# A change to a kernel

A Trainium2 kernel in Tile for eight cores. Each change is traced through the code before it is run; then its result is given, and at the end why.

## The reference

~~~python
import numpy as np
import jax
import jax.numpy as jnp
def _softmax(x, axis=-1):
    return jax.nn.softmax(x, axis=axis)
def _gelu(x):
    return jax.nn.gelu(x, approximate=True)
def _silu(x):
    return jax.nn.silu(x)
def _sigmoid(x):
    return jax.nn.sigmoid(x)
def _layernorm(x, axis=-1, eps=1e-05):
    m = jnp.mean(x, axis=axis, keepdims=True)
    v = jnp.var(x, axis=axis, keepdims=True)
    return (x - m) / jnp.sqrt(v + eps)
def _scatter_add(tgt, idx, src, axis=0):
    return tgt.at[idx].add(src)
def _segment_sum(src, seg, n):
    return jax.ops.segment_sum(src, seg, n)
kernel_name = 'mk_macaron_d1_jaxref_r8_813a41'
def setup_float32(seed: int=0):
    np.random.seed(seed)
    _w = jnp.asarray
    def _L0_attn_setup():
        import jax, jax.numpy as jnp
        import numpy as np
        HIDDEN = 128
        HEADS = 16
        HEAD_DIM = HIDDEN // HEADS
        B, S = (4, 256)
        key = jax.random.key(0)
        ks = jax.random.split(key, 10)
        scale = 1.0 / np.sqrt(HIDDEN)
        def lin(k):
            return jax.random.uniform(k, (HIDDEN, HIDDEN), jnp.float32, -scale, scale)
        return {'x': jax.random.normal(ks[0], (B, S, HIDDEN), jnp.float32), 'Wq': lin(ks[1]), 'bq': jnp.zeros((HIDDEN,), jnp.float32), 'Wk': lin(ks[2]), 'bk': jnp.zeros((HIDDEN,), jnp.float32), 'Wv': lin(ks[3]), 'bv': jnp.zeros((HIDDEN,), jnp.float32), 'Wo': lin(ks[4]), 'bo': jnp.zeros((HIDDEN,), jnp.float32), 'head_mask': jnp.ones((HEADS,), jnp.float32)}
    _L0_attn_in = _L0_attn_setup()
    def _L0_ffn_setup():
        import jax, jax.numpy as jnp
        import numpy as np
        B, S, D = (1, 256, 128)
        E, K, F = (8, 2, 176)
        NS = 2
        SCALE = 2.5
        def _swiglu_mlp(x, wg, wu, wd):
            return jax.nn.silu(x @ wg) * (x @ wu) @ wd
        key = jax.random.key(0)
        ks = jax.random.split(key, 8)
        s = 0.02
        return {'hidden_states': jax.random.normal(ks[0], (B, S, D), jnp.float32), 'gate_w': jax.random.normal(ks[1], (E, D), jnp.float32) * s, 'w_gate': jax.random.normal(ks[2], (E, D, F), jnp.float32) * s, 'w_up': jax.random.normal(ks[3], (E, D, F), jnp.float32) * s, 'w_down': jax.random.normal(ks[4], (E, F, D), jnp.float32) * s, 'sw_gate': jax.random.normal(ks[5], (D, F * NS), jnp.float32) * s, 'sw_up': jax.random.normal(ks[6], (D, F * NS), jnp.float32) * s, 'sw_down': jax.random.normal(ks[7], (F * NS, D), jnp.float32) * s}
    _L0_ffn_in = _L0_ffn_setup()
    _d = {'L0_attn_x': _L0_attn_in['x'], 'L0_attn_Wq': _L0_attn_in['Wq'], 'L0_attn_bq': _L0_attn_in['bq'], 'L0_attn_Wk': _L0_attn_in['Wk'], 'L0_attn_bk': _L0_attn_in['bk'], 'L0_attn_Wv': _L0_attn_in['Wv'], 'L0_attn_bv': _L0_attn_in['bv'], 'L0_attn_Wo': _L0_attn_in['Wo'], 'L0_attn_bo': _L0_attn_in['bo'], 'L0_attn_head_mask': _L0_attn_in['head_mask'], 'L0_ffn_gate_w': _L0_ffn_in['gate_w'], 'L0_ffn_w_gate': _L0_ffn_in['w_gate'], 'L0_ffn_w_up': _L0_ffn_in['w_up'], 'L0_ffn_w_down': _L0_ffn_in['w_down'], 'L0_ffn_sw_gate': _L0_ffn_in['sw_gate'], 'L0_ffn_sw_up': _L0_ffn_in['sw_up'], 'L0_ffn_sw_down': _L0_ffn_in['sw_down']}
    _x0 = _d['L0_attn_x']
    _d['L0_attn_x'] = jax.random.normal(jax.random.fold_in(jax.random.key(0), 1), (16, 512, 128), dtype=_x0.dtype)
    del _x0
    return _d
def reference_float32(L0_attn_x, L0_attn_Wq, L0_attn_bq, L0_attn_Wk, L0_attn_bk, L0_attn_Wv, L0_attn_bv, L0_attn_Wo, L0_attn_bo, L0_attn_head_mask, L0_ffn_gate_w, L0_ffn_w_gate, L0_ffn_w_up, L0_ffn_w_down, L0_ffn_sw_gate, L0_ffn_sw_up, L0_ffn_sw_down):
    def _L0_attn_ref(x, Wq, bq, Wk, bk, Wv, bv, Wo, bo, head_mask):
        import jax, jax.numpy as jnp
        import numpy as np
        HIDDEN = 128
        HEADS = 16
        HEAD_DIM = HIDDEN // HEADS
        B, S = (4, 256)
        b, s, _ = x.shape
        q = (x @ Wq.T + bq).reshape(b, s, HEADS, HEAD_DIM)
        k = (x @ Wk.T + bk).reshape(b, s, HEADS, HEAD_DIM)
        v = (x @ Wv.T + bv).reshape(b, s, HEADS, HEAD_DIM)
        attn = jnp.einsum('bqhd,bkhd->bhqk', q, k) / np.sqrt(HEAD_DIM).astype(np.float32)
        attn = jax.nn.softmax(attn, axis=-1)
        attn = attn * head_mask[None, :, None, None]
        out = jnp.einsum('bhqk,bkhd->bqhd', attn, v).reshape(b, s, HIDDEN)
        return out @ Wo.T + bo
    def _L0_ffn_ref(hidden_states, gate_w, w_gate, w_up, w_down, sw_gate, sw_up, sw_down):
        import jax, jax.numpy as jnp
        import numpy as np
        B, S, D = (1, 256, 128)
        E, K, F = (8, 2, 176)
        NS = 2
        SCALE = 2.5
        def _swiglu_mlp(x, wg, wu, wd):
            return jax.nn.silu(x @ wg) * (x @ wu) @ wd
        identity = hidden_states
        x = hidden_states.reshape(-1, hidden_states.shape[-1])
        T = x.shape[0]
        logits = x.astype(jnp.float32) @ gate_w.astype(jnp.float32).T
        scores = jax.nn.softmax(logits, axis=-1)
        topk_w, topk_i = jax.lax.top_k(scores, K)
        topk_w = topk_w / (topk_w.sum(-1, keepdims=True) + 1e-20) * SCALE
        combine = jnp.zeros((T, E), jnp.float32).at[jnp.arange(T)[:, None], topk_i].set(topk_w)
        g = jax.nn.silu(jnp.einsum('td,edf->etf', x, w_gate)) * jnp.einsum('td,edf->etf', x, w_up)
        expert_out = jnp.einsum('etf,efd->etd', g, w_down)
        y = jnp.einsum('te,etd->td', combine, expert_out).astype(x.dtype)
        y = y.reshape(identity.shape)
        return y + _swiglu_mlp(identity, sw_gate, sw_up, sw_down)
    x = L0_attn_x
    x = x + 0.5 * _L0_ffn_ref(_layernorm(x, axis=-1), L0_ffn_gate_w, L0_ffn_w_gate, L0_ffn_w_up, L0_ffn_w_down, L0_ffn_sw_gate, L0_ffn_sw_up, L0_ffn_sw_down)
    x = x + _L0_attn_ref(_layernorm(x, axis=-1), L0_attn_Wq, L0_attn_bq, L0_attn_Wk, L0_attn_bk, L0_attn_Wv, L0_attn_bv, L0_attn_Wo, L0_attn_bo, L0_attn_head_mask)
    x = x + 0.5 * _L0_ffn_ref(_layernorm(x, axis=-1), L0_ffn_gate_w, L0_ffn_w_gate, L0_ffn_w_up, L0_ffn_w_down, L0_ffn_sw_gate, L0_ffn_sw_up, L0_ffn_sw_down)
    return x
_drawn_inputs = setup_float32
def setup_float32(seed=0):
    import zlib
    import numpy as np
    out = dict(_drawn_inputs(seed))
    spreads = {'L0_attn_bq': (0.0, 0.8),
     'L0_attn_bk': (0.0, 0.8),
     'L0_attn_bv': (0.0, 0.1),
     'L0_attn_bo': (0.0, 0.1)}
    factors = {'L0_attn_Wq': 5.166,
     'L0_attn_Wk': 5.061,
     'L0_attn_Wv': 3.099,
     'L0_ffn_gate_w': 5.436,
     'L0_ffn_w_gate': 4.739,
     'L0_ffn_w_up': 4.699,
     'L0_ffn_w_down': 4.7,
     'L0_ffn_sw_gate': 5.903,
     'L0_ffn_sw_up': 5.89,
     'L0_ffn_sw_down': 5.904}
    for name, (base, spread) in spreads.items():
        noise = np.random.default_rng([zlib.crc32(name.encode()), seed]).standard_normal(out[name].shape)
        drawn = base * np.exp(spread * noise) if base else spread * noise
        out[name] = jnp.asarray(drawn.astype(out[name].dtype))
    for name, factor in factors.items():
        out[name] = (out[name] * factor).astype(out[name].dtype)
    return out
def setup_inputs():
    return {k: jnp.asarray(v).astype(jnp.bfloat16) for k, v in setup_float32(0).items()}
def reference(**inputs):
    out = reference_float32(**{k: v.astype(jnp.float32) for k, v in inputs.items()})
    return jax.tree.map(lambda v: v.astype(jnp.bfloat16), out)
~~~

## The kernel

This version passes the check below.

~~~python
import concourse.bass as bass
import concourse.tile as tile
from concourse import mybir
from concourse.masks import make_identity
BF = mybir.dt.bfloat16
HF = mybir.dt.float16
F32 = mybir.dt.float32
ACT = mybir.ActivationFunctionType
OP = mybir.AluOpType
AX = mybir.AxisListType
ET = mybir.EngineType
NB = 2
T = 512
NT = 4
D = 128
E = 8
F = 176
NR = 11
NS = 3
SF = 352
NC = NR + NS
Q = 256
SCALE = 8 ** -0.5
KAPPA = 7.1
RC_MIN, RC_MAX = 1e-34, 1e28
CHUNKS = [NR, NR + 1, NR + 2] + list(range(NR))
def input_shard_spec():
    return {"L0_attn_x": (("core_a", "core_b", "hbm"), None, None)}
class K:
    pass
def run(gen):
    for _ in gen:
        pass
class Fill:
    def __init__(self, rate):
        self.rate, self.credit, self.now, self.chains = rate, 0.0, 0, []
        self.hurry = False
        self.late, self.last = [], []
    def flush(self):
        late, self.late, self.last = self.late + self.last, [], []
        for f in late:
            f()
    def add(self, gen, front=False, want=None):
        c = K()
        c.gen, c.last = gen, self.now if want is None else self.now - 9
        c.want = next(gen, None) if want is None else want
        if c.want is not None:
            self.chains.insert(0, c) if front else self.chains.append(c)
    def step(self):
        self.now += 1
        self.credit = min(self.credit + self.rate, max(2.0, self.rate))
        self.bank, self.pair = False, 0
        for light in (True, False):
            for c in list(self.chains):
                self.serve(c, light)
    def serve(self, c, light):
        while c.want is not None:
            flags, wait = c.want
            wait = min(wait, 1) if self.hurry and "h" not in flags else wait
            need = 2 * flags.count("p") + flags.count("h")
            if (light and need) or self.pair + need > 2 or self.now - c.last < wait:
                return
            if ("a" in flags and self.bank) or ("h" in flags and self.credit < 1.0):
                return
            self.bank = self.bank or "a" in flags
            self.pair += need
            self.credit -= "h" in flags
            c.last = self.now
            c.want = next(c.gen, None)
        self.chains.remove(c)
    def drain(self, between=lambda: None, more=lambda: False):
        self.hurry, self.credit = True, -self.rate
        while more() or any(c.want[1] == 0 for c in self.chains):
            self.step()
            between()
            self.flush()
        self.hurry = False
def load_weights(s):
    nc, tc, ins, cp = s.nc, s.tc, s.ins, s.const
    s.xin = [cp.tile([128, NT, D], BF, name=f"xin{b}") for b in range(NB)]
    def load_x(b):
        nc.sync.dma_start(out=s.xin[b][:], in_=ins["L0_attn_x"][b].rearrange("(p t) d -> p t d", t=NT))
    def load(eng, name, shape, src, dt=BF):
        t = cp.tile(shape, dt, name=name)
        eng.dma_start(out=t[:], in_=src)
        return t
    load_x(0)
    s.gw = load(nc.scalar, "gw", [E, D], ins["L0_ffn_gate_w"][:, :])
    s.swg = cp.tile([128, NS * 128], BF, name="swg")
    s.swu = cp.tile([128, NS * 128], BF, name="swu")
    s.swd = cp.tile([128, NS, D], BF, name="swd")
    nc.scalar.dma_start(out=s.swg[:, 0:SF], in_=ins["L0_ffn_sw_gate"][:, :])
    nc.sync.dma_start(out=s.swu[:, 0:SF], in_=ins["L0_ffn_sw_up"][:, :])
    s.wg = load(nc.scalar, "wg", [128, E, F], ins["L0_ffn_w_gate"].rearrange("e d f -> d e f"))
    s.wu = load(nc.sync, "wu", [128, E, F], ins["L0_ffn_w_up"].rearrange("e d f -> d e f"))
    s.raw = {n: load(nc.sync, "raw" + n, [128, 128], ins["L0_attn_" + n][:, :]) for n in ("Wk", "Wq", "Wv", "Wo")}
    s.wd = load(nc.sync, "wd", [128, NR, D], ins["L0_ffn_w_down"].rearrange("e (r j) d -> (e r) j d", j=NR))
    nc.sync.dma_start(out=s.swd[:, 0:2, :], in_=ins["L0_ffn_sw_down"][0:256, :].rearrange("(c p) d -> p c d", p=128))
    nc.sync.dma_start(out=s.swd[0:96, 2, :], in_=ins["L0_ffn_sw_down"][256:352, :])
    load_x(1)
    def col(name, n):
        return load(nc.sync, name + "_c", [n, 1], ins["L0_attn_" + name].rearrange("(p o) -> p o", o=1))
    s.bq_b, s.bk_b, s.bv_b = col("bq", 128), col("bk", 128), col("bv", 128)
    s.hm_b = col("head_mask", 16)
    s.bo_b = load(nc.sync, "bo_r", [1, 128], ins["L0_attn_bo"].rearrange("(o d) -> o d", o=1))
    s.identh = cp.tile([128, 128], HF, name="identh")
    make_identity(nc, s.identh[:])
    s.ident = cp.tile([128, 128], BF, name="ident")
    nc.vector.tensor_copy(s.ident[:], s.identh[:])
    s.mhalf = cp.tile([128, NT], F32, name="mhalf")
    nc.vector.memset(s.mhalf[:], -0.5)
    s.tb = cp.tile([128, E], F32, name="tb")
    for e in range(E):
        nc.vector.memset(s.tb[:, e:e + 1], -1e-5 * e)
    s.onesq = cp.tile([128, 128], BF, name="onesq")
    nc.vector.memset(s.onesq[:], 1.0)
    s.zero = cp.tile([128, T], BF, name="zero")
    nc.vector.memset(s.zero[:], 0.0)
    nc.vector.memset(s.swg[:, SF:], 0.0)
    nc.vector.memset(s.swu[:, SF:], 0.0)
    nc.vector.memset(s.swd[96:128, 2, :], 0.0)
    s.kc = [[cp.tile([128, T], HF, name=f"kc{b}_{i}") for i in range(2)] for b in range(NB)]
    s.qm = [[cp.tile([128, 4, T], HF, name=f"qm{b}_{g}") for g in range(4)] for b in range(NB)]
    s.base = cp.tile([128, T], HF, name="qbase")
    s.vp = [cp.tile([128, NT, 16, 32], HF, name=f"vp{b}") for b in range(NB)]
    nc.vector.memset(s.vp[0][:], 0.0)
    nc.vector.memset(s.vp[0][:, :, :, 8:9], 1.0)
    warm(s, 9)
    ps = s.acc([128, 512], BF, "wT_ps")
    nc.tensor.transpose(ps[:, 0:E], s.gw[:], s.ident[0:E, 0:E])
    s.gwT = cp.tile([128, E], BF, name="gwT")
    nc.vector.tensor_copy(s.gwT[:], ps[:, 0:E])
def warm(s, n, pool=None):
    po = s.po.tile([128, T], F32, name="po") if pool is None else s.gu.tile([128, T], F32, name="gu")
    for _ in range(n):
        s.nc.tensor.matmul(po[:], s.onesq[:], s.zero[:], start=True, stop=True)
def clear_pads(s):
    nc, cp = s.nc, s.const
    s.own = cp.tile([128, 16], F32, name="own")
    nc.gpsimd.memset(s.own[:], 1.0)
    nc.gpsimd.affine_select(out=s.own[:], in_=s.own[:], pattern=[[-8, 16]], compare_op=OP.is_ge,
                            fill=0.0, base=0, channel_multiplier=1)
    nc.gpsimd.affine_select(out=s.own[:], in_=s.own[:], pattern=[[8, 16]], compare_op=OP.is_ge,
                            fill=0.0, base=7, channel_multiplier=-1)
    s.selh = cp.tile([16, 128], BF, name="selh")
    nc.gpsimd.memset(s.selh[:], 1.0)
    nc.gpsimd.affine_select(out=s.selh[:], in_=s.selh[:], pattern=[[1, 128]], compare_op=OP.is_ge,
                            fill=0.0, base=0, channel_multiplier=-8)
    nc.gpsimd.affine_select(out=s.selh[:], in_=s.selh[:], pattern=[[-1, 128]], compare_op=OP.is_ge,
                            fill=0.0, base=7, channel_multiplier=8)
    s.wsq = cp.tile([128, 2, 128], BF, name="wsq")
    for i, n in enumerate(("Wk", "Wq")):
        nc.gpsimd.tensor_tensor(s.wsq[:, i, :], s.raw[n][:], s.raw[n][:], OP.mult)
    for b in range(NB):
        for i in range(2):
            nc.gpsimd.memset(s.kc[b][i][64:128, :], 1.0)
    nc.gpsimd.memset(s.vp[1][:], 0.0)
    nc.gpsimd.memset(s.vp[1][:, :, :, 8:9], 1.0)
def attn_weights(s):
    nc, cp, raw = s.nc, s.const, s.raw
    ps = s.acc([128, 4, 128], BF, "wT_ps")
    for i, n in enumerate(("Wk", "Wq", "Wv", "Wo")):
        nc.tensor.transpose(ps[:, i, :], raw[n][:], s.ident[:])
    yield
    wall = cp.tile([128, 4, 128], BF, name="wall")
    nc.vector.tensor_copy(wall[:], ps[:])
    s.wT = {n: wall[:, i, :] for i, n in enumerate(("Wk", "Wq", "Wv", "Wo"))}
    yield
    pw = s.acc([128, 512], F32, "ws_ps")
    nc.tensor.matmul(pw[:, 0:256], s.onesq[:], s.wsq[:].rearrange("p a b -> p (a b)"), start=True, stop=True)
    yield
    w2 = cp.tile([128, 2], F32, name="w2")
    nc.vector.tensor_reduce(w2[:], pw[:, 0:256].rearrange("p (a b) -> p a b", a=2), AX.X, OP.add)
    pr = cp.tile([128, 1], F32, name="w2p")
    nc.vector.tensor_scalar(pr[:], w2[:, 0:1], w2[:, 1:2], None, OP.mult)
    sh = cp.tile([128, 1], F32, name="shf")
    nc.gpsimd.tensor_tensor(sh[:], pr[:], s.mhalf[:, 0:1], OP.pow)
    s.bias = {}
    for n, b in (("bk", s.bk_b), ("bq", s.bq_b)):
        s.bias[n] = cp.tile([128, 1], F32, name=n + "_f")
        nc.vector.tensor_copy(s.bias[n][:], b[:])
    yield
    shift = cp.tile([128, 1], F32, name="shift")
    nc.vector.tensor_scalar(shift[:], sh[:], pr[:], -KAPPA / 128 / SCALE, OP.mult, OP.mult)
    nc.vector.tensor_scalar(s.base[:], s.identh[:, 64:65].to_broadcast([128, T]), shift[:], None, OP.mult)
    for b in range(NB):
        for g in range(4):
            nc.sync.dma_start(out=s.qm[b][g][:], in_=s.base[:].unsqueeze(1).to_broadcast([128, 4, T]))
    s.bvr = cp.tile([128, 128], BF, name="bvr")
    nc.vector.tensor_copy(s.bvr[:], s.bv_b[:].to_broadcast([128, 128]))
    yield
def out_weights(s):
    nc, cp = s.nc, s.const
    yield "a", 2
    pm = s.acc([128, 512], F32, "wm_ps")
    nc.tensor.matmul(pm[:, 0:1], s.selh[:], s.hm_b[:], start=True, stop=True)
    hm = cp.tile([128, 1], F32, name="hm")
    nc.vector.tensor_copy(hm[:], pm[:, 0:1])
    s.woT = cp.tile([128, 128], BF, name="woT")
    nc.vector.tensor_scalar(s.woT[:], s.wT["Wo"], hm[:], None, OP.mult)
    yield "a", 2
    pb = s.acc([128, 512], F32, "wb_ps")
    nc.tensor.matmul(pb[:, 0:128], s.bvr[:], s.woT[:], start=True, stop=False)
    nc.tensor.matmul(pb[:, 0:128], s.onesq[0:1, :], s.bo_b[:], start=False, stop=True)
    s.bfin = cp.tile([128, 128], F32, name="bfin")
    nc.vector.tensor_copy(s.bfin[:], pb[:, 0:128])
def norm_pair(s, x, t0, xn):
    nc = s.nc
    st = s.work.tile([128, 2, 6], F32, name="ln_st")
    mv = s.work.tile([128, 2, 2], F32, name="ln_mv")
    rs = s.work.tile([128, 2], F32, name="ln_rs")
    for t in range(2):
        nc.vector.bn_stats(st[:, t, :], x[:, t0 + t, :])
    for t in range(2):
        nc.vector.bn_aggr(mv[:, t, :], st[:, t, :])
    nc.vector.tensor_scalar(rs[:], mv[:, :, 1], 1e-5, None, OP.add)
    p = nc.gpsimd.tensor_tensor(rs[:], rs[:], s.mhalf[:, 0:2], OP.pow)
    def apply():
        for t in range(2):
            nc.vector.tensor_scalar(xn[:, t0 + t, :], x[:, t0 + t, :], mv[:, t, 0:1], rs[:, t:t + 1],
                                    OP.subtract, OP.mult)
    return p, apply
def norm_pieces(s, x, xn):
    yield "l", 0
    _, apply = norm_pair(s, x, 0, xn)
    yield "l", 2
    apply()
def layernorm(s, x, nt):
    xn = s.work.tile([128, NT, D], HF, name="ln_xn")
    parts = [norm_pair(s, x, t0, xn) for t0 in range(0, nt, 2)]
    for _, apply in parts:
        apply()
    return xn, parts[-1][0]
def flip(s, xn, nt, out):
    nc = s.nc
    ps = s.acc([128, NT, 128], HF, "tr_ps")
    for t in range(nt):
        nc.tensor.transpose(ps[:, t, :], xn[:, t, :], s.identh[:])
    return lambda: nc.vector.tensor_copy(out, ps[:, 0:nt, :].rearrange("p a b -> p (a b)"))
def logits(s, xT, nt):
    nc = s.nc
    sh = [128, nt, E]
    def tl(name, shape, dt=F32):
        return s.work.tile([128, NT] + shape, dt, name=name)[:, 0:nt]
    pl = s.acc([128, NT, E], F32, "rt_ps")[:, 0:nt]
    for t in range(nt):
        nc.tensor.matmul(pl[:, t, :], xT[:, 128 * t:128 * t + 128], s.gwT[:], start=True, stop=True)
    def rest():
        lg = tl("rt_lg", [E])
        nc.vector.tensor_tensor(lg, pl, s.tb[:].unsqueeze(1).to_broadcast(sh), OP.add)
        top = tl("rt_top", [8])
        for t in range(nt):
            nc.vector.max(top[:, t, :], lg[:, t, :])
        dl = tl("rt_dl", [E])
        nc.vector.tensor_tensor(dl, lg, top[:, :, 0:1].to_broadcast(sh), OP.subtract)
        mk = tl("rt_mk", [E])
        nc.vector.tensor_tensor(mk, lg, top[:, :, 1:2].to_broadcast(sh), OP.is_ge)
        return dl, mk
    return rest
def combine(s, dl, mk, nt):
    nc = s.nc
    sh = [128, nt, E]
    def tl(name, shape, dt=F32):
        return s.work.tile([128, NT] + shape, dt, name=name)[:, 0:nt]
    ex = tl("rt_ex", [E])
    nc.scalar.activation(ex, dl, ACT.Exp)
    def rest():
        return _combine(s, ex, mk, nt, tl, sh)
    return rest
def _combine(s, ex, mk, nt, tl, sh):
    nc = s.nc
    em = tl("rt_em", [E])
    nc.vector.tensor_tensor(em, ex, mk, OP.mult)
    s12 = tl("rt_s12", [])
    nc.vector.tensor_reduce(s12, em, AX.X, OP.add)
    z = tl("rt_z", [])
    nc.vector.tensor_reduce(z, ex, AX.X, OP.add)
    dn = tl("rt_dn", [])
    nc.vector.scalar_tensor_tensor(dn, z, 1e-20, s12, OP.mult, OP.add)
    rc = tl("rt_rc", [])
    nc.vector.reciprocal(rc, dn)
    cw = tl("rt_cw", [E])
    nc.vector.scalar_tensor_tensor(cw, em, 2.5, rc.unsqueeze(2).to_broadcast(sh), OP.mult, OP.mult)
    cr = tl("rt_cr", [E, 16], HF)
    nc.gpsimd.tensor_copy(cr, cw.unsqueeze(3).to_broadcast([128, nt, E, 16]))
    return cr
def spread(s, cr, nt, pc):
    nc = s.nc
    for t in range(nt):
        nc.tensor.matmul(pc[:, 128 * t:128 * t + 128], cr[:, t].rearrange("p e r -> p (e r)"), s.identh[:],
                         start=True, stop=True)
    return pc
def gate_up(s, c, xT, pg, pu):
    nc = s.nc
    wgv = s.wg[:].rearrange("d e (r j) -> d j (e r)", j=NR)
    wuv = s.wu[:].rearrange("d e (r j) -> d j (e r)", j=NR)
    lg = wgv[:, c] if c < NR else s.swg[:, 128 * (c - NR):128 * (c - NR) + 128]
    lu = wuv[:, c] if c < NR else s.swu[:, 128 * (c - NR):128 * (c - NR) + 128]
    nc.tensor.matmul(pg, lg, xT, start=True, stop=True)
    nc.tensor.matmul(pu, lu, xT, start=True, stop=True)
def down(s, h, t, py):
    nc = s.nc
    for k, c in enumerate(CHUNKS):
        lw = s.wd[:, c, :] if c < NR else s.swd[:, c - NR, :]
        nc.tensor.matmul(py, h[:, c, 128 * t:128 * t + 128], lw, start=k == 0, stop=k == NC - 1)
def ffn_fill(s, x, out):
    nc, w = s.nc, s.work
    n = 256
    xn = w.tile([128, 2, D], HF, name="ln_xn2")
    yield from norm_pieces(s, x, xn)
    yield "a", 1
    xT = w.tile([128, n], HF, name="ffn_xT")
    s.fill.late.append(flip(s, xn, 2, xT[:]))
    yield "a", 1
    lg, cr = [], []
    rest = logits(s, xT, 2)
    s.fill.late.append(lambda: lg.extend(rest()))
    yield "l", 1
    weigh = combine(s, *lg, 2)
    s.fill.late.append(lambda: cr.append(weigh()))
    h = s.hid.tile([128, NC, n], HF, name="ffn_h")
    cb = None
    held = []
    for k, c in enumerate(CHUNKS):
        if k == 5:
            yield "a", 1
            cb = w.tile([128, n], HF, name="ffn_cb")
            pc = spread(s, cr[0], 2, s.acc([128, T], F32, "rc_ps"))
            s.fill.late.append(lambda: nc.vector.tensor_copy(cb[:], pc[:, 0:n]))
        yield "h", 0
        gu = s.gu.tile([128, 2, n], F32, name="gu")
        gate_up(s, c, xT[:], gu[:, 0], gu[:, 1])
        a = w.tile([128, n], HF, name="ffn_a", bufs=4)
        def rest(gu=gu, a=a):
            th = w.tile([128, n], HF, name="ffn_th", bufs=4)
            nc.scalar.activation(th[:], gu[:, 0], ACT.Tanh, scale=0.5)
            nc.vector.scalar_tensor_tensor(a[:], th[:], 1.0, gu[:, 0], OP.add, OP.mult)
        def last(c=c, gu=gu, a=a, cb=cb):
            nc.vector.tensor_tensor(h[:, c], a[:], gu[:, 1], OP.mult)
            if c < NR:
                held.append(c)
            if cb is not None:
                for c2 in held:
                    nc.gpsimd.tensor_tensor(h[:, c2], h[:, c2], cb[:, 0:n], OP.mult)
                held.clear()
        s.fill.late.append(rest)
        s.fill.last.append(last)
    for t in range(2):
        yield "h", 3 - 2 * t
        py = s.gu.tile([128, 2, n], F32, name="gu")
        down(s, h, t, py[:, 0, 0:D])
        def last(t=t, py=py):
            nc.vector.scalar_tensor_tensor(out[:, t, :], py[:, 0, 0:D], 0.25, x[:, t, :], OP.mult, OP.add)
        s.fill.late.append(last)
def ffn_head(s, x, nt, head):
    xn = s.work.tile([128, nt, D], HF, name="ffh_xn")
    yield from norm_pieces(s, x, xn)
    yield "a", 1
    xT = s.work.tile([128, T], HF, name="ffw_xT")
    s.fill.late.append(flip(s, xn, nt, xT[:, 0:128 * nt]))
    yield "a", 1
    rest = logits(s, xT[:, 0:128 * nt], nt)
    s.fill.late.append(lambda: head.extend((xT, *rest())))
def ffn_wide(s, x, out, nt, head=None):
    nc, w = s.nc, s.work
    n = 128 * nt
    per = T // n
    first = head is None
    if first:
        xn, p = layernorm(s, x, nt)
        with s.tc.issue_after(p.ins):
            clear_pads(s)
        xT = w.tile([128, T], HF, name="ffw_xT")[:, 0:n]
        flip(s, xn, nt, xT)()
        dl, mk = logits(s, xT, nt)()
    else:
        xT, dl, mk = head[0][:, 0:n], head[1], head[2]
    h = s.hid.tile([128, NC, n], HF, name=f"ffw_h{nt}", bufs=1)
    groups = [CHUNKS[i:i + per] for i in range(0, NC, per)]
    if per == 2:
        groups = [[11, 12], [13]] + [[2 * i, 2 * i + 1] for i in range(5)] + [[10]]
    ps = {}
    def mm(gi):
        g = groups[gi]
        m = len(g) * n
        if gi % 3 == 2:
            pg, pu = (s.gu.tile([128, T], F32, name="gu")[:, 0:m] for _ in range(2))
        else:
            pt = s.sp.tile([128, 2, T], F32, name="sp")
            pg, pu = pt[:, 0, 0:m], pt[:, 1, 0:m]
        for k, c in enumerate(g):
            gate_up(s, c, xT, pg[:, k * n:(k + 1) * n], pu[:, k * n:(k + 1) * n])
        ps[gi] = pg, pu
    for gi in range(3):
        mm(gi)
    if first:
        warm(s, 3)
    cr = cb = pc = None
    held, py, done = [], [], 0
    def add_down(gi):
        if not py:
            py.append(s.po.tile([128, nt, D], F32, name="po"))
            keep(True)
        for c in groups[gi]:
            lw = s.wd[:, c, :] if c < NR else s.swd[:, c - NR, :]
            for t in range(nt):
                nc.tensor.matmul(py[0][:, t, :], h[:, c, 128 * t:128 * t + 128], lw,
                                 start=False, stop=c == groups[-1][-1] and t == nt - 1)
    def keep(start=False):
        nc.tensor.matmul(py[0][:].rearrange("p t d -> p (t d)"), s.onesq[:], s.zero[:, 0:n], start=start, stop=False)
    for gi, g in enumerate(groups):
        m = len(g) * n
        pg, pu = ps.pop(gi)
        a = w.tile([128, T], HF, name="ffw_a", bufs=3)
        c0 = g[0]
        hv = h[:, c0:c0 + len(g), :]
        av, uv = (v.rearrange("p (k n) -> p k n", n=n) for v in (a[:, 0:m], pu))
        if not first and gi == 0:
            cr = combine(s, dl, mk, nt)()
        if first and gi == 0:
            th = w.tile([128, T], HF, name="ffw_th", bufs=3)
            nc.scalar.activation(th[:, 0:m], pg, ACT.Tanh, scale=0.5)
            nc.vector.scalar_tensor_tensor(a[:, 0:m], th[:, 0:m], 1.0, pg, OP.add, OP.mult)
            nc.vector.scalar_tensor_tensor(hv, av, 0.5, uv, OP.mult, OP.mult)
            cr = combine(s, dl, mk, nt)()
        else:
            nc.scalar.activation(a[:, 0:m], pg, ACT.Silu)
            if gi % 2 == 0:
                us = w.tile([128, T], HF, name="ffw_u", bufs=3)
                nc.scalar.copy(us[:, 0:m], pu)
                uv = us[:, 0:m].rearrange("p (k n) -> p k n", n=n)
            nc.vector.tensor_tensor(hv, av, uv, OP.mult)
        if gi == 3:
            pc = spread(s, cr, nt, s.po.tile([128, T], F32, name="po"))
        if gi == 4:
            cb = w.tile([128, T], HF, name="rt_cb")
            nc.scalar.copy(cb[:, 0:n], pc[:, 0:n])
        if gi + 3 < len(groups):
            mm(gi + 3)
        if cb is not None:
            while done <= gi - 3:
                add_down(done)
                done += 1
        if not first and 0 < done:
            keep()
        if c0 < NR:
            held.append((gi, hv, len(g)))
        if cb is not None:
            for i, hv2, lg in held:
                eng = nc.vector if i % 3 == 1 or i > len(groups) - 5 else nc.gpsimd
                eng.tensor_tensor(hv2, hv2, cb[:, 0:n].unsqueeze(1).to_broadcast([128, lg, n]), OP.mult)
            held = []
        yield
    for gi in range(done, len(groups)):
        add_down(gi)
    if first:
        warm(s, 14, s.gu)
    for t in range(nt):
        nc.vector.scalar_tensor_tensor(out[:, t, :], py[0][:, t, :], 0.5, x[:, t, :], OP.mult, OP.add)
        yield
def residual(s, b, x):
    s.nc.gpsimd.tensor_tensor(s.xb[b][:], x, s.bfin[:].unsqueeze(1).to_broadcast([128, NT, D]), OP.add)
def values(s, b, half, xT):
    nc = s.nc
    pv = s.acc([128, 2, 128], F32, "v_ps")
    for t in range(2):
        nc.tensor.matmul(pv[:, t, :], xT[:, 128 * t:128 * t + 128], s.wT["Wv"], start=True, stop=True)
    s.fill.late.append(lambda: nc.vector.tensor_copy(s.vp[b][:, 2 * half:2 * half + 2, :, 0:8],
                                                     pv[:].rearrange("p t (h d) -> p t h d", d=8)))
def scatter(s, b, k, q, cols, first=False):
    nc = s.nc
    for i in range(first, 2):
        nc.sync.dma_start(out=s.kc[b][i][0:64, cols], in_=k[64 * i:64 * i + 64, :])
    for h in range(4 * first, 16):
        r = 8 * (h % 8)
        nc.sync.dma_start(out=s.qm[b][h // 4][r:r + 8, h % 4, cols], in_=q[8 * h:8 * h + 8, :])
def qkv_first(s, xn, busy):
    nc = s.nc
    xT, q, k = (s.work.tile([128, T], HF, name=n, bufs=1) for n in ("at_xT", "at_q", "at_k"))
    cols = [slice(0, Q), slice(Q, T)]
    def project(half):
        c = cols[half]
        gu = s.gu.tile([128, 2, Q], F32, name="gu")
        for i, n in enumerate(("Wk", "Wq")):
            nc.tensor.matmul(gu[:, i, :], s.wT[n], xT[:, c], start=True, stop=True)
        if half:
            nc.vector.tensor_scalar(s.kc[0][0][0:64, c], gu[0:64, 0, :], s.bias["bk"][0:64, :], None, OP.add)
        else:
            nc.scalar.activation(s.kc[0][0][0:64, c], gu[0:64, 0, :], ACT.Identity, bias=s.bias["bk"][0:64, :])
        def rest():
            nc.vector.tensor_scalar(q[:, c], gu[:, 1, :], s.bias["bq"][:], None, OP.add)
            if not half:
                group(c)
            nc.scalar.activation(k[64:128, c], gu[64:128, 0, :], ACT.Identity, bias=s.bias["bk"][64:128, :])
            scatter(s, 0, k[:, c], q[:, c], c, True)
        return rest
    def group(c):
        for h in range(4):
            nc.vector.tensor_scalar(s.qm[0][0][0:32, h, c], q[0:32, c], s.own[0:32, h:h + 1], None, OP.mult)
    first = flip(s, xn[:, 0:2, :], 2, xT[:, cols[0]])
    warm(s, 2)
    first()
    rest = project(0)
    second = flip(s, xn[:, 2:4, :], 2, xT[:, cols[1]])
    warm(s, 10)
    rest()
    second()
    busy()
    yield "h", 0
    s.fill.late.append(project(1))
    yield "a", 1
    values(s, 0, 0, xT[:, cols[0]])
    yield "a", 1
    values(s, 0, 1, xT[:, cols[1]])
    yield "l", 1
    group(cols[1])
def qkv_second(s, b, half, x):
    nc, w = s.nc, s.work
    cols = slice(256 * half, 256 * half + 256)
    xs = x[:, 2 * half:2 * half + 2, :]
    xn = w.tile([128, 2, D], HF, name="ln_xn2")
    yield from norm_pieces(s, xs, xn)
    yield "a", 1
    xT = w.tile([128, 256], HF, name="at_xT2")
    s.fill.late.append(flip(s, xn, 2, xT[:]))
    yield "h", 1
    gu = s.gu.tile([128, 2, 256], F32, name="gu")
    kq = w.tile([128, 2, 256], HF, name="at_kq")
    for i, n in enumerate("kq"):
        nc.tensor.matmul(gu[:, i, :], s.wT["W" + n], xT[:], start=True, stop=True)
    def rest():
        for i, n in enumerate("kq"):
            nc.vector.tensor_scalar(kq[:, i, :], gu[:, i, :], s.bias["b" + n][:], None, OP.add)
        scatter(s, b, kq[:, 0, :], kq[:, 1, :], cols)
        s.loaded.add((b, half))
    s.fill.late.append(rest)
    yield "a", 1
    values(s, b, half, xT)
    yield "l", 2
    nc.gpsimd.tensor_tensor(s.xb[b][:, 2 * half:2 * half + 2, :], xs,
                            s.bfin[:].unsqueeze(1).to_broadcast([128, 2, D]), OP.add)
def head_out(s, b, qh, g, og, at):
    nc = s.nc
    yield "a", 2
    pt2 = s.acc([128, 2, 4, 32], BF, "tr_ps")
    for t in range(2):
        nc.tensor.transpose(pt2[:, t].rearrange("p j r -> p (j r)"), og[:, 128 * t:128 * t + 128], s.ident[:])
    def rest():
        rc = s.rcs[b][qh][:, g]
        nc.vector.reciprocal(rc, pt2[:, :, :, 8])
        nc.vector.tensor_tensor(at[:].rearrange("p t (g j d) -> p g t j d", g=4, d=8)[:, g],
                                pt2[:, :, :, 0:8], rc.unsqueeze(3).to_broadcast([128, 2, 4, 8]), OP.mult)
    s.fill.late.append(rest)
def project(s, b, qh, at, out):
    nc = s.nc
    yield "a", 1
    pa = s.acc([128, 2, 128], HF, "tr_ps")
    for t in range(2):
        nc.tensor.transpose(pa[:, t, :], at[:, t, :], s.identh[:])
    aT = s.work.tile([128, Q], HF, name="at_aT")
    s.fill.late.append(lambda: nc.vector.tensor_copy(aT[:], pa[:].rearrange("p a b -> p (a b)")))
    yield "a", 1
    pw = s.acc([128, 2, 128], F32, "wo_ps")
    for t in range(2):
        nc.tensor.matmul(pw[:, t, :], aT[:, 128 * t:128 * t + 128], s.woT[:], start=True, stop=True)
    s.fill.late.append(lambda: nc.vector.tensor_tensor(out, pw[:], s.xb[b][:, 2 * qh:2 * qh + 2, :], OP.add))
def chain(*gens):
    for g in gens:
        yield from g
def call(f, *args):
    yield "l", 1
    f(*args)
def attend(s, fill, x2, ready):
    nc = s.nc
    tiles = [(b, qh, g, kp2, jp) for b in range(NB) for qh in range(2) for g in range(4)
             for kp2 in range(2) for jp in range(2)]
    sps, pts = {}, {}
    st = K()
    def qk(i):
        b, qh, g, kp2, jp = tiles[i]
        qs = slice(Q * qh, Q * qh + Q)
        assert b == 0 or {(b, 0), (b, 1)} <= s.loaded, i
        sp = s.sp.tile([128, 2, 2, Q], F32, name="sp")
        for k in range(2):
            ks = slice(128 * (2 * kp2 + k), 128 * (2 * kp2 + k) + 128)
            nc.tensor.matmul(sp[:, k], s.kc[b][g // 2][:, ks], s.qm[b][g][:, 2 * jp:2 * jp + 2, qs],
                             start=True, stop=True)
        sps[i] = sp
    def ex(i):
        pts[i] = s.pp.tile([128, 2, 2, Q], BF, name="pt")
        nc.scalar.activation(pts[i][:], sps.pop(i)[:], ACT.Exp, scale=SCALE)
    def pv(i):
        b, qh, g, kp2, jp = tiles[i]
        if kp2 == 0:
            st.po = s.po.tile([128, Q], F32, name="po")
            if g == 0:
                st.at = s.work.tile([128, 2, 128], HF, name="at_at")
        for k in range(2):
            kt = 2 * kp2 + k
            for j in range(4):
                nc.tensor.matmul(st.po[32 * j:32 * j + 32, :], s.vp[b][:, kt, 4 * g + j, :],
                                 pts[i - 1 + j // 2][:, k, j % 2, :], start=kt == 0, stop=kt == NT - 1)
        pts.pop(i)
        pts.pop(i - 1)
        if kp2 == 1:
            og = s.work.tile([128, Q], BF, name="at_og")
            nc.vector.tensor_copy(og[:], st.po[:])
            c = head_out(s, b, qh, g, og, st.at)
            if g == 3:
                c = chain(c, project(s, b, qh, st.at, x2[b][qh][:]), ready(b, qh))
            fill.add(c, front=g < 3)
    qk(0)
    for i in range(len(tiles)):
        if i + 1 < len(tiles):
            qk(i + 1)
        ex(i)
        fill.flush()
        if i >= 2 and i % 2 == 0:
            pv(i - 1)
        fill.step()
    pv(len(tiles) - 1)
def extremes(s, b, qh):
    i = 2 * b + qh
    r = s.rcs[b][qh][:].rearrange("p g t j -> p (g t j)")
    s.nc.vector.tensor_reduce(s.ext[:, 0, i:i + 1], r, AX.X, OP.max)
    s.nc.vector.tensor_reduce(s.ext[:, 1, i:i + 1], r, AX.X, OP.min)
def shift_flag(s):
    nc, tc = s.nc, s.tc
    w = s.work
    ext = s.ext
    bad = w.tile([128, 8], BF, name="fl_bad")
    nc.vector.tensor_scalar(bad[:, 0:4], ext[:, 0, :], RC_MAX, None, OP.is_gt)
    nc.vector.tensor_scalar(bad[:, 4:8], ext[:, 1, :], RC_MIN, None, OP.is_lt)
    ps = s.po.tile([128, 8], F32, name="po")
    nc.tensor.matmul(ps[:], s.onesq[:], bad[:], start=True, stop=True)
    mine = s.state.tile([128, 8], BF, name="fl_mine")
    nc.vector.tensor_copy(mine[:], ps[:])
    every = s.state.tile([128, 8, 8], BF, name="fl_every")
    with tc.collective(replica_groups=[list(range(8))], shared_outs=[every[:]], sems=1) as cc:
        (recv,) = cc.sems
        inc = cc.remote_dma_broadcast_einops(every[:], mine[:], remote_sem=recv, repeat="R p f -> S p R f")
        cc.wait_inc(recv, inc, acquire=[every[:]])
    tot = w.tile([1, 1], F32, name="fl_tot")
    nc.vector.tensor_reduce(tot[:], every[0:1].rearrange("p r f -> p (r f)"), AX.X, OP.max)
    cnt = s.state.tile([1, 1], mybir.dt.int32, name="fl_cnt")
    nc.vector.tensor_copy(cnt[:], tot[:])
    s.cnt = cnt
def attention_max(s, b, qh, out):
    nc = s.nc
    w = s.work
    vp = s.vp[b]
    at = w.tile([128, 2, 128], HF, name="at_at")
    for t in range(2):
        q0 = Q * qh + 128 * t
        for hd in range(16):
            sp = s.sp.tile([128, T], F32, name="sp")
            nc.tensor.matmul(sp[:], s.qm[b][hd // 4][:, hd % 4, q0:q0 + 128], s.kc[b][hd // 8][:], start=True, stop=True)
            mx = w.tile([128, 1], F32, name="am_mx")
            nc.vector.tensor_reduce(mx[:], sp[:], AX.X, OP.max)
            ng = w.tile([128, 1], F32, name="am_ng")
            nc.vector.tensor_scalar(ng[:], mx[:], -SCALE, None, OP.mult)
            p = w.tile([128, T], BF, name="am_p")
            den = w.tile([128, 1], F32, name="am_den")
            nc.scalar.activation(p[:], sp[:], ACT.Exp, bias=ng[:], scale=SCALE, accum_out=den[:])
            tp = s.acc([128, NT, 128], BF, "tr_ps")
            for kt in range(NT):
                nc.tensor.transpose(tp[:, kt, :], p[:, 128 * kt:128 * kt + 128], s.ident[:])
            pT = w.tile([128, NT, 128], BF, name="am_pT")
            nc.vector.tensor_copy(pT[:], tp[:])
            po = s.po.tile([128, 8], F32, name="po")
            for kt in range(NT):
                nc.tensor.matmul(po[:], pT[:, kt, :], vp[:, kt, hd, 0:8], start=kt == 0, stop=kt == NT - 1)
            rc = w.tile([128, 1], F32, name="am_rc")
            nc.vector.reciprocal(rc[:], den[:])
            nc.vector.tensor_scalar(at[:, t, 8 * hd:8 * hd + 8], po[:], rc[:], None, OP.mult)
    s.fill = Fill(1.0)
    s.fill.add(project(s, b, qh, at, out))
    s.fill.drain(more=lambda: s.fill.chains)
def send(s, b, qh):
    nc, tc = s.nc, s.tc
    ev = s.state.tile([128, 8, 2 * D], BF, name=f"ev_{b}_{qh}")
    with tc.collective(replica_groups=[list(range(8))], shared_outs=[ev[:]], sems=1) as cc:
        (recv,) = cc.sems
        inc = cc.remote_dma_broadcast_einops(
            ev[:], s.x3[b][qh][:].rearrange("p t d -> p (t d)"), remote_sem=recv, repeat="R p f -> S p R f")
        cc.wait_inc(recv, inc, acquire=[ev[:]])
    ov = s.outs[0].rearrange("(r b) (p h t) d -> b h p r (t d)", b=NB, h=2, t=2)
    nc.sync.dma_start(out=ov[b, qh], in_=ev[:])
def kernel(tc, ins, outs):
    nc = tc.nc
    s = K()
    s.nc, s.tc, s.ins, s.outs = nc, tc, ins, outs
    s.loaded = set()
    with (
        tc.sbuf_pool(name="const", bufs=1) as const,
        tc.sbuf_pool(name="state", bufs=1) as state,
        tc.sbuf_pool(name="work", bufs=3) as work,
        tc.sbuf_pool(name="hid", bufs=3) as hid,
        tc.sbuf_pool(name="pp", bufs=5) as pp,
        tc.psum_pool(name="spool", bufs=2) as sp,
        tc.psum_pool(name="gupool", bufs=3) as gu,
        tc.psum_pool(name="popool", bufs=1) as po,
    ):
        s.const, s.state, s.work, s.hid, s.pp, s.sp, s.gu, s.po = const, state, work, hid, pp, sp, gu, po
        def acc(shape, dt, name):
            return gu.tile(shape, dt, name=name, tag="gu")
        s.acc = acc
        load_weights(s)
        x1 = [state.tile([128, NT, D], F32, name=f"x1_{b}") for b in range(NB)]
        s.rcs = [[state.tile([128, 4, 2, 4], F32, name=f"rc_{b}_{q}") for q in range(2)] for b in range(NB)]
        s.xb = [state.tile([128, NT, D], F32, name=f"xb_{b}") for b in range(NB)]
        x2 = [[state.tile([128, 2, D], F32, name=f"x2_{b}_{q}") for q in range(2)] for b in range(NB)]
        s.x3 = [[state.tile([128, 2, D], BF, name=f"x3_{b}_{q}") for q in range(2)] for b in range(NB)]
        s.ext = state.tile([128, 2, 4], F32, name="fl_ext")
        def ffn1(b, half):
            sl = slice(2 * half, 2 * half + 2)
            return ffn_fill(s, s.xin[b][:, sl, :], x1[b][:, sl, :])
        def ffn2(b, q):
            return chain(ffn_fill(s, x2[b][q][:], s.x3[b][q][:]), call(send, s, b, q))
        halves = [ffn1(1, half) for half in range(2)]
        wants = [next(h) for h in halves]
        s.fill = fill = Fill(2.0)
        def half_done(half):
            if half:
                fill.rate = 1.5
            fill.add(qkv_second(s, 1, half, x1[1][:]), front=True)
        with tc.manual_schedule(engines={ET.PE, ET.Activation, ET.DVE, ET.Pool}):
            wide = ffn_wide(s, s.xin[0][:], x1[0][:], NT)
            prep = attn_weights(s)
            for gi in range(NC):
                next(wide)
                if gi in (0, 1, 5, 6, 7):
                    next(prep, None)
                if gi in (6, 9, 10, 11):
                    wants[0] = next(halves[0])
                if gi in (8, 12):
                    wants[1] = next(halves[1])
                fill.flush()
            run(prep)
            fill.add(chain(halves[0], call(half_done, 0)), want=wants[0])
            fill.step()
            weigh, *late = fill.late
            fill.late = []
            xn = work.tile([128, NT, D], HF, name="ln_xn")
            next(wide)
            next(wide)
            apply0 = norm_pair(s, x1[0], 0, xn)[1]
            next(wide)
            next(wide)
            apply1 = norm_pair(s, x1[0], 2, xn)[1]
            late.pop(0)()
            fill.last.pop(0)()
            apply0()
            apply1()
            def busy():
                late.pop(0)()
                fill.last.pop(0)()
            first = qkv_first(s, xn, busy)
            first_wants = next(first)
            weigh()
            fill.add(first, front=True, want=first_wants)
            fill.add(chain(halves[1], call(half_done, 1)), want=wants[1])
            fill.add(chain(out_weights(s), call(residual, s, 0, x1[0][:])))
            head = []
            def ready(b, qh):
                c = call(extremes, s, b, qh)
                return chain(c, ffn2(b, qh) if (b, qh) != (1, 1) else ffn_head(s, x2[1][1][:], 2, head))
            attend(s, fill, x2, ready)
            fill.rate = 1.0
            fill.drain(lambda: warm(s, 2), lambda: len(head) < 3)
        with tc.manual_schedule(engines={ET.PE, ET.Activation, ET.DVE}):
            for k, _ in enumerate(ffn_wide(s, x2[1][1][:], s.x3[1][1][:], 2, head)):
                if k == 2:
                    shift_flag(s)
                if fill.chains and k % 2 == 0:
                    fill.now += 9
                    fill.credit = 2.0
                    fill.step()
                else:
                    fill.flush()
        send(s, 1, 1)
        bad = nc.values_load(s.cnt[:], min_val=0, max_val=128)
        with tc.If(bad > 0):
            for b in range(NB):
                for q in range(2):
                    attention_max(s, b, q, x2[b][q][:])
                    s.fill = Fill(1.0)
                    s.fill.add(ffn2(b, q))
                    s.fill.drain(more=lambda: s.fill.chains)
~~~

## The check

Each version is built for the chip and then run in the instruction-level simulator with its race detector on. The run must end, and the outputs must be finite and agree with the reference within bounds. A version can fail by a data race, a semaphore race, a deadlock, NaN or inf, wrong values, a read of memory that it has not written, or a refusal by the build. The simulator fills memory that was never written with NaN and refuses most reads of bytes that still belong to an earlier tile. Tile gives a tile its slot at its first write; tiles of one tag take their slots in the order in which the code first writes them, while other ready work may be reordered; a deadlock over slots is found when the kernel is built.

## Change 1, to the kernel above

~~~diff
--- before.py
+++ after.py
@@ -614,9 +614,9 @@
         if i + 1 < len(tiles):
             qk(i + 1)
         ex(i)
-        fill.flush()
         if i >= 2 and i % 2 == 0:
             pv(i - 1)
+        fill.flush()
         fill.step()
     pv(len(tiles) - 1)
 def extremes(s, b, qh):
@@ -640,6 +640,9 @@
         (recv,) = cc.sems
         inc = cc.remote_dma_broadcast_einops(every[:], mine[:], remote_sem=recv, repeat="R p f -> S p R f")
         cc.wait_inc(recv, inc, acquire=[every[:]])
+    s.every = every
+def shift_count(s):
+    nc, w, every = s.nc, s.work, s.every
     tot = w.tile([1, 1], F32, name="fl_tot")
     nc.vector.tensor_reduce(tot[:], every[0:1].rearrange("p r f -> p (r f)"), AX.X, OP.max)
     cnt = s.state.tile([1, 1], mybir.dt.int32, name="fl_cnt")
@@ -772,12 +775,13 @@
             for k, _ in enumerate(ffn_wide(s, x2[1][1][:], s.x3[1][1][:], 2, head)):
                 if k == 2:
                     shift_flag(s)
-                if fill.chains and k % 2 == 0:
+                fill.flush()
+                if k in (3, 5):
                     fill.now += 9
                     fill.credit = 2.0
                     fill.step()
-                else:
-                    fill.flush()
+            fill.drain(more=lambda: fill.chains)
+            shift_count(s)
         send(s, 1, 1)
         bad = nc.values_load(s.cnt[:], min_val=0, max_val=128)
         with tc.If(bad > 0):
~~~

### Trace

1. The diff, hunk by hunk.
   - In `attend`, `fill.flush()` moves from before `pv(i - 1)` to after it. This touches every deferred evacuation (gu slots, `s.vp`, `s.kc`, `s.qm`, `at`) against `pv`'s matmuls and the `og` copy.
   - `shift_flag` is split. `s.every` carries the gathered tile, and `shift_count` does the reduce and writes `s.cnt`.
   - In the tail loop, `fill.flush()` runs at every k and a fill step only at k = 3 and 5. A final `fill.drain` and `shift_count(s)` follow.

2. Who depends on a deferred closure before `pv`? `pv` reads `s.vp[b][:, kt, 4 * g + j, :]` and `pts`. `vp[0]` columns 0:8 are written by `values`, through `s.fill.late.append(lambda: nc.vector.tensor_copy(s.vp[b]...`. That copy is traced only at a flush, so the trip on which `values(s, 0, 0, ...)` runs has to be found.

3. State before `attend`. `halves[0]` is advanced four times after its first `next`, so `wants[0]` is `("l", 1)`. The lone `fill.step()` (now = 1) serves `combine`, then two `"h", 0` chunks. Credit goes 2, 1, 0, and `pair` becomes 2. This agrees with `weigh, *late = fill.late` and the two later pops of `late` and `fill.last`. `first` is then added with `front=True`, want `("h", 0)`, `last` = 1 - 9 = -8.

4. First trips of `attend`.
   - i = 0: `qk(1)`, `ex(0)`, no pv, flush. Step: now = 2, credit back to 2. The light pass skips `first` because `need` is 1. The heavy pass takes it first: `project(1)` runs, `last` = 2, next want `("a", 1)`, which 2 - 2 = 0 blocks.
   - i = 1: `qk(2)`, `ex(1)`, no pv. The flush traces the rest of `project(1)`. Step: now = 3; `first` leads the chains, 3 - 2 = 1 meets its wait, and `self.bank` is False. So `values(s, 0, 0, ...)` writes its PSUM tile and appends the `vp[0]` copy to `late`.
   - i = 2: `qk(3)`, `ex(2)`, then `pv(1)`, and only then the flush holding the `vp[0]` copy.

5. What does `pv(1)` read? Tile 1 is b = 0, qh = 0, g = 0, kp2 = 0, jp = 1, so kt = 0 and 1, heads 0 to 3. The half-0 copy writes `2 * half:2 * half + 2`, which is kt 0 and 1: exactly those bytes. Before the change the flush traced the copy first, giving a read after write. Now the matmuls are traced first. Tile derives dependencies from traced order, so the copy becomes a later write that waits for the read.

6. Are the bytes unwritten then? `nc.vector.memset(s.vp[0][:], 0.0)` and the memset of column 8 to 1.0 in `load_weights` wrote them. Thus the numerator gets zeros for 256 of 512 keys while column 8 still sums the full denominator. Nothing is NaN, stale or unordered; `rc` stays sound, so the extremes flag does not ask for `attention_max`.

7. Middle and last trips. `values(s, 0, 1, ...)` runs at now = 4 (i = 2), its copy is traced at the flush of i = 3, and `pv(3)` at i = 4 reads kt 2 and 3 correctly. Groups g = 1 to 3 find both halves. For b = 1, the first `pv` is at i = 34; the exact trip of those copies is not needed for the finding. The damage is at least four of sixteen heads for 256 tokens of each core's batch 0.

8. Could the move deadlock first? DVE now runs the `og` copy before the evacuations. That copy waits for `pv` on PE, which waits for exps already issued on ACT and for `po` freed by the preceding `og` copy. The gu evacuations of trip i are still traced before that trip's step takes new gu slots. No cycle appears.

9. Tail. `mm(5)` holds two gu slots until gi = 5. A step at k = 3 can take the third for a `down`; the second `down` wants `("h", 1)`, so it cannot join the same step. The flush at k = 4 releases it. At k = 5 `mm(8)` takes two slots and one is left. The final drain ends on empty chains, its rate of 1.0 restoring credit.

10. `shift_count` reads `s.every`, assigned at k = 2 after `cc.wait_inc(recv, inc, acquire=[every[:]])`. `s.cnt` is set before `values_load`. This place closes.

11. Size of the error: the lost half carries real softmax weight, and `Wv` is scaled by 3.099, so a quarter of the attention channels for those tokens lose about half their sum. This enters the residual and the second router. The forecast is finite wrong values, certain on every schedule, since the traced order fixes it.

Verdict before the run: it gives wrong values (chance of passing: 4 in 100).

### Result

The version gave wrong values.

~~~text
AssertionError: relative error 8.967030e-02 > 2e-2
assert 0.08967029576290715 < 0.02
~~~

## Trying a fix

Steps 4 to 6 already found it: the relative error 8.967030e-02 against 2e-2 fits `pv(1)` reading the zeros of `s.vp[0]`. A repair must trace that copy before `pv(1)`; an extra flush at i = 2 alone keeps the new order on every other trip.

~~~diff
--- before.py
+++ after.py
@@ -615,4 +615,6 @@
             qk(i + 1)
         ex(i)
+        if i == 2:
+            fill.flush()
         if i >= 2 and i % 2 == 0:
             pv(i - 1)
~~~

At i = 2 the copy of `values(s, 0, 0, ...)` is traced before `pv(1)`, and the later flush finds empty lists. The half-1 copy is traced at i = 3, before `pv(3)`. For b = 1 the assert on `s.loaded` places the projections by trip 29, so both copies should precede `pv(33)` at i = 34. No tile or slot is added. The remaining risk is a second wrong value in the tail's drain, which looks ordered and is small. Chance of passing: 92 in 100.

The patched version passed the check.

The pass confirms that tracing the `vp[0]` copy before `pv(1)` is enough; the patched version was not run on a chip. The patch cures the fault and gives up the later flush only at i = 2, where the trip returns to the original order. The b = 1 copies and the new tail passed together with it; neither was tested alone. The order still rests on a literal trip number, so another filling schedule would need a new look.

## Why change 1 failed

The rule that decides the case is that Tile takes dependencies from traced order: a write traced after a read waits for that read, and never supplies it. It comes from Tile's dependency tracking, and the order itself from the code. Before the change, the `fill.flush()` ahead of `pv(i - 1)` protected these lines. The code settles that a chip would be harmed: the program itself orders the read before the write, on every schedule.

The trace in hindsight. Steps 4 to 6 decided it, and they hold, including now = 3 for the step that queues the copy.

Step 9 is false in "At k = 5 `mm(8)` takes two slots". With nt = 2 the groups number 8, indices 0 to 7; `if gi + 3 < len(groups)` last calls `mm(7)` at gi = 4, so k = 5 issues no `mm`.

Step 9 also did not list which chains are left at the tail, so its step at k = 3 taking a `down` was a guess. Step 7 left the b = 1 copies open. The patched version keeps the changed order for them and keeps the new tail, and its pass shows that neither breaks the check.

To carry over. When a flush of deferred writes moves past a consumer, find the trip on which each deferred write is queued and check that it is still traced before its first reader. A buffer that was memset turns such a slip into finite wrong values.
